# A change to a kernel

A Trainium2 kernel in Tile. Each change is traced through the code before it is run; then its result is given, and at the end why.

## The inputs

From the reference program:

~~~python
kernel_name = 'mk_adj_resnorm_d4_adj_256_d8f031'
~~~

The reference program's inputs, by name, type and shape:

~~~text
x: float32 [32, 512, 256]
adj: float32 [32, 512, 512]
L0_gnn_eps: float32 [1]
L0_gnn_W1: float32 [256, 512]
L0_gnn_b1: float32 [512]
L0_gnn_W2: float32 [512, 256]
L0_gnn_b2: float32 [256]
L1_gnn_W: float32 [256, 256]
L1_gnn_b: float32 [256]
L1_gnn_alpha: float32 []
L2_gnn_W_rel: float32 [256, 256]
L2_gnn_b_rel: float32 [256]
L2_gnn_W_root: float32 [256, 256]
L2_gnn_ln_gamma: float32 [256]
L2_gnn_ln_beta: float32 [256]
L3_gnn_epsilon: float32 []
L3_gnn_W1: float32 [256, 1024]
L3_gnn_b1: float32 [1024]
L3_gnn_rms_weight: float32 [1024]
L3_gnn_W2: float32 [1024, 256]
L3_gnn_b2: float32 [256]
~~~

## The kernel

This version passes the check below.

~~~python
from contextlib import ExitStack
from dataclasses import dataclass, field
import concourse.bass as bass
import concourse.tile as tile
from concourse import mybir
from concourse.masks import make_identity
from concourse._compat import with_exitstack
F32 = mybir.dt.float32
AF = mybir.ActivationFunctionType
ALU = mybir.AluOpType
P = 128
LN_EPS = 1e-5
RMS_EPS = 1e-6
def span(ap):
    n = 1
    for d in ap.shape[1:]:
        n *= d
    return n
def in_psum(x):
    return isinstance(x, Part) and x.room.pool.psum
def matmul_time(n):
    return (0.223 if n <= 128 else 0.003 + n * 0.00167), 0.163
def flip_time(n):
    return 0.001 + n * 0.00085, 0.163
def vector_time(n):
    return 0.06 + n * 0.00106, 0.085
def stats_time(n):
    return 0.095 + n * 0.00092, 0.082
def scalar_time(n):
    return 0.19 + n * 0.00078, 0.1
def gpsimd_time(n):
    return 0.15 + n * 0.0024, 0.05
def power_time(n):
    return 0.37 + n * 0.158, 0.04
def move_time(kbytes):
    return kbytes / 370, 2.8
def spread_time():
    return 0.6, 6.0
HAND = dict(tensor=0.25, vector=0.13, scalar=0.13, gpsimd=0.18, sync=0.2)
RULES = [
    (period, pace, last, near)
    for period, pace in ((30, 1), (60, 1), (76, 1), (76, 2), (84, 2), (90, 3), (1000, 1))
    for last in (20,)
    for near in (0, 1, 2, 4, 8)
]
class Pool:
    def __init__(self, tiles, grain, spare, psum):
        self.tiles, self.grain, self.spare, self.psum = tiles, grain, spare, psum
        self.clear()
    def clear(self):
        self.rooms = [None] * len(self.tiles)
    def free(self):
        return sorted(
            (0.0 if r is None else r.until, i)
            for i, r in enumerate(self.rooms)
            if r is None or not r.left
        )
class Room:
    def __init__(self, pool):
        self.pool = pool
        self.uses = 0
        self.clear()
    def clear(self):
        self.index = None
        self.left = self.uses
        self.until = 0.0
class Part:
    def __init__(self, room, model=None, steps=()):
        self.room, self.steps = room, steps
        self.model = room.pool.tiles[0] if model is None else model
        self.shape = self.model.shape
    def then(self, step):
        return Part(self.room, step(self.model), (*self.steps, step))
    def __getitem__(self, i):
        return self.then(lambda v: v[i])
    def shaped(self, *shape):
        n = 1
        for d in shape:
            n *= d
        names = "abcd"[: len(shape)]
        kw = dict(zip(names, shape))
        return self.then(
            lambda v: v[:, 0:n].rearrange(f"p ({' '.join(names)}) -> p {' '.join(names)}", **kw)
        )
    def strided(self, offset, *dims):
        return self.then(
            lambda v: bass.AP(
                tensor=v.tensor, offset=v.offset + offset, ap=[list(v.ap[0]), *map(list, dims)]
            )
        )
    def spread(self, *shape):
        return self.then(lambda v: v.to_broadcast(list(shape)))
    def place(self):
        v = self.room.pool.tiles[self.room.index]
        for step in self.steps:
            v = step(v)
        return v
@dataclass
class Op:
    graph: int
    rank: tuple
    ways: dict
    port: set
    rooms: list = field(default_factory=list)
    behind: int = 0
    then: list = field(default_factory=list)
    start: float = 0.0
    way: str = ""
class Plan:
    def __init__(self, nc, flight):
        self.nc = nc
        self.flight = flight
        self.ops = []
        self.graph = 0
        self.writer, self.readers = {}, {}
    def grains(self, x):
        part = isinstance(x, Part)
        key, ap = (x.room, x.model) if part else (x.tensor.name, x)
        grain = x.room.pool.grain if part else P
        starts = [ap.offset]
        dims = list(ap.ap)[1:]
        for step, n in dims[:-1]:
            starts = [s + step * i for s in starts for i in range(n)] if step else starts
        step, n = dims[-1]
        return {
            (key, g)
            for s in starts
            for g in range(s // grain, (s + step * (n - 1)) // grain + 1)
        }
    def add(self, ways, out, ins, ordered=None, port=()):
        me = len(self.ops)
        op = Op(self.graph, (self.graph, me), ways, port)
        self.ops.append(op)
        before, results = set(), set()
        writes = self.grains(out) if out is not None else set()
        if ordered is not None:
            writes = writes | {(ordered, "order")}
        reads = set().union(*(self.grains(x) for x in ins)) if ins else set()
        for g in reads:
            if g in self.writer:
                results.add(self.writer[g])
        for g in reads - writes:
            self.readers.setdefault(g, []).append(me)
        for g in writes:
            if g in self.writer:
                before.add(self.writer[g])
            before.update(self.readers.pop(g, ()))
            self.writer[g] = me
        before = (before | results) - {me}
        for i in before:
            self.ops[i].then.append((me, i in results))
        op.behind = len(before)
        for x in (out, *ins):
            if isinstance(x, Part) and x.room not in op.rooms:
                op.rooms.append(x.room)
                x.room.uses += 1
    def do(self, out, *ways, ordered=None):
        ins = []
        port = set()
        for e, method, _, args, kw in ways:
            tiles = [x for x in (*args, *kw.values()) if isinstance(x, (bass.AP, Part))]
            ins += tiles
            if e == "gpsimd" and kw.get("op") != ALU.pow or e == "vector" and not (
                method.startswith("bn_") or any(in_psum(x) for x in tiles)
            ):
                port.add(e)
        def issue(engine, method, args, kw):
            def put(x):
                return x.place() if isinstance(x, Part) else x
            getattr(getattr(self.nc, engine), method)(
                put(out), *(put(x) for x in args), **{k: put(x) for k, x in kw.items()}
            )
        self.add(
            {
                e: (times, lambda e=e, m=method, args=args, kw=kw: issue(e, m, args, kw))
                for e, method, times, args, kw in ways
            },
            out, ins, ordered, port,
        )
    def move(self, engine, out, src, times, inward=True):
        def issue():
            getattr(self.nc, engine).dma_start(
                *(x.place() if isinstance(x, Part) else x for x in (out, src))
            )
        self.add({engine: (times, issue)}, out if inward else None, [] if inward else [src])
    def needs(self, pace, near):
        work, need = {}, []
        dist=[20.0]*len(self.ops)
        for op in self.ops:
            t = op.ways.get("tensor")
            need.append(work.get(op.graph, 0.0) * pace if t else 1e3)
            if t:
                work[op.graph] = work.get(op.graph, 0.0) + t[0][0]
        for i in range(len(self.ops) - 1, -1, -1):
            op = self.ops[i]
            cost = min(sum(w[0]) for w in op.ways.values()) + 0.1
            for n, _ in op.then:
                if self.ops[n].graph == op.graph:
                    need[i] = min(need[i], need[n] - cost)
                    if "tensor" in self.ops[n].ways: dist[i]=0.0
                    else: dist[i]=min(dist[i], dist[n]+cost)
        for i, op in enumerate(self.ops):
            if "tensor" not in op.ways:
                need[i] += near * min(dist[i],20)
        return need
    def best(self):
        rule = min(RULES, key=lambda rule: self.order(*rule)[0])
        return self.order(*rule)[1]
    def order(self, period, pace, last, near):
        final = max(op.graph for op in self.ops) - self.flight + 1
        rank = [
            (min(op.graph, final) * period + max(op.graph - final, 0) * last + need, i)
            for i, (op, need) in enumerate(zip(self.ops, self.needs(pace, near)))
        ]
        behind = [op.behind for op in self.ops]
        ready = [dict.fromkeys(op.ways, 0.0) for op in self.ops]
        left = {}
        for op in self.ops:
            left[op.graph] = left.get(op.graph, 0) + 1
            for r in op.rooms:
                r.clear()
                r.pool.clear()
        free = dict.fromkeys(("tensor", "vector", "scalar", "gpsimd", "sync"), 0.0)
        oldest, port = 0, 0.0
        can_start = {i for i, n in enumerate(behind) if not n}
        done = []
        while can_start:
            while oldest in left and not left[oldest]:
                oldest += 1
            room_at = {}
            def rooms_free(op):
                count = {}
                for r in op.rooms:
                    if r.index is None:
                        count[r.pool] = count.get(r.pool, 0) + 1
                at = 0.0
                for pool, n in count.items():
                    if pool not in room_at:
                        room_at[pool] = pool.free()
                    n += pool.spare[min(op.graph - oldest, len(pool.spare) - 1)]
                    if op.graph - oldest >= self.flight or n > len(room_at[pool]):
                        return None
                    at = max(at, room_at[pool][n - 1][0])
                return at
            best = {}
            for i in can_start:
                op = self.ops[i]
                wait = rooms_free(op)
                if wait is None:
                    continue
                at = {
                    e: max(free[e], wait, ready[i][e], port if e in op.port else 0.0)
                    for e in op.ways
                }
                way = min(at, key=lambda e: at[e] + sum(op.ways[e][0]))
                best.setdefault(way, []).append((at[way], rank[i], i))
            if not best:
                return 1e12, None
            t, engine = min((min(c)[0], e) for e, c in best.items())
            _, _, i = min((r, s, i) for s, r, i in best[engine] if s <= t + 1e-6)
            op = self.ops[i]
            op.start, op.way = t, engine
            busy, tail = op.ways[engine][0]
            free[engine] = t + busy
            if engine in op.port:
                port = t + busy + tail
            for r in op.rooms:
                if r.index is None:
                    r.index = r.pool.free()[0][1]
                    r.pool.rooms[r.index] = r
                r.left -= 1
                r.until = max(r.until, t + busy + tail + 0.1)
            left[op.graph] -= 1
            for n, result in op.then:
                behind[n] -= 1
                for e in ready[n]:
                    if e != engine or e != "tensor" and result:
                        ready[n][e] = max(ready[n][e], t + busy + tail + HAND[e])
                if not behind[n]:
                    can_start.add(n)
            can_start.remove(i)
            done.append(op)
        return max(op.start for op in done), done
@with_exitstack
def tile_gnn_stack(ctx: ExitStack, tc: tile.TileContext, a: dict, out: bass.AP):
    nc = tc.nc
    B, N, D = a["x"].shape
    NC = N // P
    DC = D // P
    HID0 = a["L0_gnn_W1"].shape[1]
    HID3 = a["L3_gnn_W1"].shape[1]
    FC0 = HID0 // P
    FC3 = HID3 // P
    HC = NC // 2
    TH = N // 2
    FH = FC3 // 2
    FLIGHT, ROOMS, SMALL = 3, 34, 12
    const = ctx.enter_context(tc.tile_pool(name="const", bufs=1))
    work = ctx.enter_context(tc.tile_pool(name="work", bufs=1))
    psum = ctx.enter_context(tc.tile_pool(name="psum", bufs=1, space=bass.MemoryType.PSUM))
    plan = Plan(nc, FLIGHT)
    def pool(kind, name, n, size, grain, spare):
        return Pool(
            [kind.tile([P, size], F32, tag=f"{name}{i}", name=f"{name}{i}") for i in range(n)],
            grain, spare, kind is psum,
        )
    banks = pool(psum, "ps", 8, N, N, (0, 2, 2))
    rooms = pool(work, "room", ROOMS, NC * D, P, (0, 6, 10))
    smalls = pool(work, "few", SMALL, 64, 4, (0, 2, 4))
    def vector(method, n, *args, **kw):
        return "vector", method, vector_time(n), args, kw
    def gpsimd(method, n, *args, **kw):
        return "gpsimd", method, gpsimd_time(n), args, kw
    def scalar(func, n, x, **kw):
        return "scalar", "activation", scalar_time(n), (x,), dict(func=func, **kw)
    def mm(o, lhsT, rhs, first, last):
        kw = dict(start=first, stop=last, skip_group_check=True)
        way = "tensor", "matmul", matmul_time(rhs.shape[-1]), (lhsT, rhs), kw
        plan.do(o, way, ordered=o.room)
    def flip(o, x):
        plan.do(o, ("tensor", "transpose", flip_time(P), (x, ident), {}), ordered=o.room)
    def act(o, x, func, **kw):
        plan.do(o, scalar(func, span(o), x, **kw))
    def copy(o, x):
        plan.do(o, scalar(AF.Copy, span(o), x), vector("tensor_copy", span(o), x))
    def both(method, o, x, y, engines):
        plan.do(o, *(e(method, span(o), x, y) for e in engines))
    def add(o, x, y, *engines):
        both("tensor_add", o, x, y, engines or (vector,))
    def sub(o, x, y, *engines):
        both("tensor_sub", o, x, y, engines or (vector,))
    def mul(o, x, y):
        both("tensor_mul", o, x, y, (vector,))
    def ts(o, x, s1, s2, op0, op1=None):
        kw = dict(op0=op0) if op1 is None else dict(op0=op0, op1=op1)
        plan.do(o, vector("tensor_scalar", span(o), x, s1, s2, **kw))
    def stt(o, x, s, y, op0, op1):
        plan.do(o, vector("scalar_tensor_tensor", span(o), x, s, y, op0=op0, op1=op1))
    def inv_sqrt(o, x):
        n = span(o)
        plan.do(
            o, ("gpsimd", "tensor_tensor", power_time(n), (x, mhalf[:, 0:n]), dict(op=ALU.pow))
        )
    def room(*shape):
        return Part(Room(rooms)).shaped(*shape)
    def small(*shape):
        return Part(Room(smalls)).shaped(*shape)
    def bank(*shape):
        return Part(Room(banks)).shaped(*shape)
    def tok():
        return room(NC, D)
    def half(t, h):
        return t[:, h * HC : (h + 1) * HC]
    class Wide:
        def __init__(self, n):
            self.n = n
            self.rooms = [room(2, N) for _ in range(n // 2)]
        def chunk(self, f):
            return self.rooms[f // 2][:, f % 2, :]
        def pair(self, f):
            return self.rooms[f // 2]
    def constant(name, shape):
        return const.tile(shape, F32, tag=name, name=name)
    def row(name):
        v = a[name]
        t = constant(name, [P, v.shape[0]])
        plan.move("scalar", t, v.partition_broadcast(P), spread_time())
        return t
    def col(name):
        v = a[name]
        t = constant(name + "_c", [P, v.shape[0] // P])
        plan.move("scalar", t, v.rearrange("(c p) -> p c", p=P), spread_time())
        return t
    def weight(name):
        w = a[name]
        t = constant(name, [P, w.shape[0] // P, w.shape[1]])
        size = w.shape[0] * w.shape[1] / 256
        plan.move("sync", t, w.rearrange("(c p) f -> p c f", p=P), move_time(size))
        return t
    ctx.enter_context(nc.allow_non_contiguous_dma(reason="small vectors, once"))
    ident = constant("ident", [P, P])
    make_identity(nc, ident)
    ones = constant("ones", [P, 1])
    nc.vector.memset(ones, 1.0)
    mhalf = constant("mhalf", [P, 2 * NC])
    nc.vector.memset(mhalf, -0.5)
    def seven(x, y, z, product, take, put):
        product("m1", x, True)
        t1 = take(x, 0, 0, 0)
        product("m5", z, True)
        t5 = take(z, 1, 1, 1)
        product("m2", y, True)
        put(y, t1, 0, 0)
        product("m6", x, False)
        t6 = take(x, 0, 1, 2)
        product("m3", z, False)
        put(z, t6, 0, 1)
        product("m7", x, False)
        put(x, t5, 1, 1)
        product("m4", x, False)
        put(x, None, 1, 0)
    def left_sums(left, a21, s):
        sub(s[2], left["m1"], a21, vector, gpsimd)
        add(s[0], a21, left["m4"], vector, gpsimd)
        sub(s[1], s[0], left["m1"], vector, gpsimd)
        sub(s[3], left["m2"], s[1], vector, gpsimd)
        left.update(m5=s[0], m6=s[1], m7=s[2], m3=s[3])
    def right_sums(b11, b12, b21, b22, t):
        sub(t[0], b12, b11)
        sub(t[1], b22, t[0])
        sub(t[2], b22, b12, vector, gpsimd)
        sub(t[3], b21, t[1], vector, gpsimd)
        return dict(m1=b11, m2=b21, m3=b22, m4=t[3], m5=t[0], m6=t[1], m7=t[2])
    def weight_sums(name, a11, a12, a21, a22):
        t = constant(name, [P, 3, *a11.shape[1:]])
        left = dict(m1=a11, m2=a12, m4=a22)
        left_sums(left, a21, (a21, *(t[:, i] for i in range(3))))
        return left
    class Adjacency:
        def __init__(self, b):
            self.halves = [room(HC, N) for _ in range(2)]
            for m in range(NC):
                chunk = self.halves[m // HC][:, m % HC, :]
                plan.move("sync", chunk, a["adj"][b][:, m, :], move_time(P * N / 256))
            a11, a12, a21, a22 = (
                self.halves[j][:, :, i * TH : (i + 1) * TH] for i in range(2) for j in range(2)
            )
            self.left = dict(m1=a11, m2=a12, m4=a22)
            self.a21 = a21
        def sums(self):
            with_diagonal, others = room(HC, 2, TH), room(2, HC, TH)
            s1, s3 = (with_diagonal[:, :, i, :] for i in range(2))
            s2, s4 = (others[:, i] for i in range(2))
            left_sums(self.left, self.a21, (s1, s2, s3, s4))
            self.loops = [
                *(self.halves[j].strided(j * TH, (N + P, HC), (1, P)) for j in range(2)),
                with_diagonal.strided(0, (N + P, HC), (TH, 2), (1, P)),
            ]
            kept = room(4 * HC, P)
            self.plain = [
                kept[:, 0:HC], kept[:, HC : 2 * HC],
                kept[:, 2 * HC :].then(lambda v: v.rearrange("p (k s) n -> p k s n", s=2)),
            ]
            for d, o in zip(self.plain, self.loops):
                plan.do(d, gpsimd("tensor_copy", span(o), o), scalar(AF.Copy, span(o), o))
        def restore(self):
            for d, o in zip(self.plain, self.loops):
                plan.do(o, gpsimd("tensor_copy", span(o), d), scalar(AF.Copy, span(o), d))
        def with_loops(self, loop):
            for d, o in zip(self.plain, self.loops):
                wide = loop.unsqueeze(1)
                if len(o.shape) == 4:
                    wide = wide.unsqueeze(1)
                add(o, d, wide.to_broadcast(list(o.shape)), gpsimd, vector)
        def row_sums(self):
            rows = room(N)
            s1, a11, a12 = self.left["m5"], self.left["m1"], self.left["m2"]
            add(rows[:, TH:N], s1[:, 0, :], s1[:, 1, :], gpsimd, vector)
            add(rows[:, 0:TH], a11[:, 0, :], a11[:, 1, :], gpsimd, vector)
            for k in range(HC):
                add(rows[:, 0:TH], rows[:, 0:TH], a12[:, k, :], gpsimd, vector)
            return rows
    def aggregate(x, adjacency):
        aT = room(DC, N)
        blocks = [
            x[:, j * HC : (j + 1) * HC, k * P : (k + 1) * P] for j in range(2) for k in range(2)
        ]
        t = room(4, HC, P)
        right = right_sums(*blocks, [t[:, i] for i in range(4)])
        parts = room(4, TH)
        def product(m, ps, first):
            for k in range(HC):
                mm(ps, right[m][:, k, :], adjacency.left[m][:, k, :], first and k == 0, k == HC - 1)
        def take(ps, i, k, n):
            copy(parts[:, n, :], ps)
            return parts[:, n, :]
        def put(ps, t, i, k):
            o = aT[:, k, i * TH : (i + 1) * TH]
            if t is None:
                copy(o, ps)
            else:
                add(o, ps, t)
        seven(*(bank(TH) for _ in range(3)), product, take, put)
        return aT
    def dense_tok(steps, h):
        ps = bank(HC, D)
        for n, (xT, W) in enumerate(steps):
            for i in range(HC):
                c = h * HC + i
                mm(
                    ps[:, i, :], xT[:, c * P : (c + 1) * P], W,
                    n == 0 and i == 0, n == len(steps) - 1,
                )
        return ps
    def column_sums(t):
        ps = bank(N)
        for c in range(NC):
            mm(ps[:, c : c + 1], t[:, c * P : (c + 1) * P], ones, True, True)
        return ps[:, 0:NC]
    class Norm:
        def __init__(self):
            self.r = tok()
            few = small(64)
            cut = lambda at, n: few[:, at : at + n]
            self.st = [cut(6 * c, 6) for c in range(NC)]
            self.mv = cut(24, 2 * NC).then(lambda v: v.rearrange("p (c i) -> p c i", i=2))
            self.ve, self.rstd, self.shift = (cut(32 + 8 * i, 8) for i in range(3))
        def half(self, h):
            for c in range(h * HC, (h + 1) * HC):
                r = self.r[:, c, :]
                plan.do(self.st[c], ("vector", "bn_stats", stats_time(D), (r,), {}))
                plan.do(self.mv[:, c, :], ("vector", "bn_aggr", stats_time(6), (self.st[c],), {}))
        def scales(self, *affine):
            n = len(affine) * NC
            for i, (m, plus) in enumerate(affine):
                o = self.ve[:, i * NC : (i + 1) * NC]
                ts(o, self.mv[:, :, 1], m, plus, ALU.mult, ALU.add)
            inv_sqrt(self.rstd[:, 0:n], self.ve[:, 0:n])
        def scaled(self, i=0):
            y = tok()
            s, shift = (t[:, i * NC : (i + 1) * NC] for t in (self.rstd, self.shift))
            stt(shift, self.mv[:, :, 0], -1.0, s, ALU.mult, ALU.mult)
            for c in range(NC):
                r, scale = self.r[:, c, :], s[:, c : c + 1]
                plan.do(
                    y[:, c, :],
                    vector(
                        "tensor_scalar", D, r, self.mv[:, c, 0:1], scale,
                        op0=ALU.subtract, op1=ALU.mult,
                    ),
                    scalar(AF.Identity, D, r, scale=scale, bias=shift[:, c : c + 1]),
                )
            return y
    def plus_row(x, r):
        y = tok()
        for c in range(NC):
            add(y[:, c, :], x[:, c, :], r, gpsimd)
        return y
    def fold_norm(W, name):
        ps = bank(N)[:, 0:D]
        for k in range(DC):
            mm(ps, be_2[:, k : k + 1].to_broadcast([P, P]), W[:, k, :], k == 0, k == DC - 1)
        shift = constant(name, [P, D])
        copy(shift, ps)
        for k in range(DC):
            ts(W[:, k, :], W[:, k, :], g_2[:, k : k + 1], None, ALU.mult)
        return shift
    def load_x(b):
        x = tok()
        plan.move("sync", x, a["x"][b].rearrange("(p c) d -> p c d", c=NC), move_time(N * D / 256))
        return x
    def layer0(x, adjacency):
        adjacency.sums()
        adjacency.with_loops(loop0)
        aT = aggregate(x, adjacency)
        adjacency.restore()
        xb = plus_row(x, b2_0)
        h1 = Wide(FC0)
        for f in range(FC0):
            ps = bank(N)
            for k in range(DC):
                mm(ps, W1_0[:, k, f * P : (f + 1) * P], aT[:, k, :], k == 0, k == DC - 1)
            act(h1.chunk(f), ps, AF.Relu, bias=b1_0[:, f : f + 1])
        norm = Norm()
        for h in range(2):
            ps = dense_tok([(h1.chunk(k), W2_0[:, k, :]) for k in range(FC0)], h)
            add(half(norm.r, h), ps, half(xb, h))
            norm.half(h)
        norm.scales((1.0, LN_EPS))
        return norm.scaled()
    def layer1(x, adjacency):
        rows = adjacency.row_sums()
        aT = aggregate(x, adjacency)
        rs = small(NC)
        ts(rs, column_sums(rows), 1.0, None, ALU.mult)
        v, neg, s = tok(), tok(), tok()
        norm = Norm()
        for h in range(2):
            ps = dense_tok([(aT[:, k, :], W_1[:, k, :]) for k in range(DC)], h)
            for i in range(HC):
                c = h * HC + i
                stt(v[:, c, :], b_1, rs[:, c : c + 1], ps[:, i, :], ALU.mult, ALU.add)
            act(half(neg, h), half(v, h), AF.Relu, scale=-1.0)
            stt(half(s, h), half(neg, h), nalpha, half(x, h), ALU.mult, ALU.add)
            stt(half(norm.r, h), half(v, h), 0.0, half(s, h), ALU.max, ALU.add)
            norm.half(h)
        norm.scales((1.0 + LN_EPS, LN_EPS * LN_EPS), (0.25, 0.25 * LN_EPS))
        h = norm.scaled(0)
        xx = norm.scaled(1)
        u = tok()
        for c in range(NC):
            stt(u[:, c, :], shift_rel, rs[:, c : c + 1], shift_2, ALU.mult, ALU.add)
        return h, xx, u
    def layer2(h, xx, u, adjacency):
        aT = aggregate(h, adjacency)
        hT = Wide(DC)
        for j in range(DC):
            ps = bank(N)
            for c in range(NC):
                flip(ps[:, c * P : (c + 1) * P], h[:, c, j * P : (j + 1) * P])
            copy(hT.chunk(j), ps)
        t = tok()
        norm = Norm()
        for h in range(2):
            ps = dense_tok(
                [(hT.chunk(k), Wroot[:, k, :]) for k in range(DC)]
                + [(aT[:, k, :], Wrel[:, k, :]) for k in range(DC)], h,
            )
            add(half(t, h), ps, half(u, h))
            stt(half(norm.r, h), half(t, h), 0.0, half(xx, h), ALU.max, ALU.add)
            norm.half(h)
        adjacency.with_loops(loop3)
        norm.scales((1.0, LN_EPS))
        x = norm.scaled()
        return x, plus_row(x, b2_3)
    def layer3(x, xb, adjacency, b):
        aT = aggregate(x, adjacency)
        hT, acc, t = Wide(FC3), room(N), room(4, TH)
        right = right_sums(
            *(aT[:, k, j * TH : (j + 1) * TH] for k in range(2) for j in range(2)),
            [t[:, i, :] for i in range(4)],
        )
        for f0 in range(0, FH, 2):
            parts = [room(2, 2, TH) for _ in range(2)]
            def product(m, ps, first):
                for i in range(2):
                    w = A1_3[m][:, (f0 + i) * P : (f0 + i + 1) * P]
                    mm(ps[:, i, :], w, right[m], first and i == 0, True)
            def take(ps, i, j, n):
                t = parts[n // 2][:, n % 2]
                shifted(t, ps, i)
                return t
            def shifted(o, ps, i):
                for e in range(2):
                    f = i * FH + f0 + e
                    act(o[:, e, :], ps[:, e, :], AF.Identity, bias=b1_3[:, f : f + 1])
            def put(ps, t, i, j):
                f = i * FH + f0
                o = hT.pair(f)[:, :, j * TH : (j + 1) * TH]
                if t is None:
                    shifted(o, ps, i)
                else:
                    add(o, ps, t)
                if i != j:
                    sq = room(2, N)
                    act(sq, hT.pair(f), AF.Square)
                    if f == 0:
                        add(acc, sq[:, 0, :], sq[:, 1, :], vector, gpsimd)
                    else:
                        add(acc, acc, sq[:, 0, :], vector, gpsimd)
                        add(acc, acc, sq[:, 1, :], vector, gpsimd)
            seven(*(bank(2, TH) for _ in range(3)), product, take, put)
        few = small(2, NC)
        ve, rstd = few[:, 0, :], few[:, 1, :]
        ts(ve, column_sums(acc), 1.0 / HID3, RMS_EPS, ALU.mult, ALU.add)
        inv_sqrt(rstd, ve)
        pr = bank(N)
        for c in range(NC):
            flip(pr[:, c * P : (c + 1) * P], rstd[:, c : c + 1].spread(P, P))
        t1, t2, t4 = (room(FH, TH) for _ in range(3))
        for q in range(0, FH, 2):
            for f in (q, q + 1, FH + q, FH + q + 1):
                mul(hT.chunk(f), hT.chunk(f), pr)
                act(hT.chunk(f), hT.chunk(f), AF.Silu, scale=w_3[:, f : f + 1])
            b11, b12 = (hT.pair(q)[:, :, j * TH : (j + 1) * TH] for j in range(2))
            b22 = hT.pair(FH + q)[:, :, TH:N]
            t1q, t2q = t1[:, q : q + 2], t2[:, q : q + 2]
            sub(t1q, b12, b11)
            sub(t2q, b22, t1q)
            sub(b12, b22, b12, vector, gpsimd)
            sub(t4[:, q : q + 2], hT.pair(FH + q)[:, :, 0:TH], t2q, vector, gpsimd)
        norm = Norm()
        parts = room(4, HC, P)
        def block(t, i, j):
            return t[:, j * HC : (j + 1) * HC, i * P : (i + 1) * P]
        def factor(m, k):
            if m in ("m4", "m5", "m6"):
                return dict(m4=t4, m5=t1, m6=t2)[m][:, k, :]
            f = k if m in ("m1", "m7") else FH + k
            j = 0 if m in ("m1", "m2") else 1
            return hT.chunk(f)[:, j * TH : (j + 1) * TH]
        def product(m, ps, first):
            for k in range(FH):
                for i in range(HC):
                    mm(
                        ps[:, i, :], factor(m, k)[:, i * P : (i + 1) * P], A2_3[m][:, k, :],
                        first and i == 0 and k == 0, k == FH - 1,
                    )
        def take(ps, i, j, n):
            add(parts[:, n], ps, block(xb, i, j))
            return parts[:, n]
        def put(ps, t, i, j):
            add(block(norm.r, i, j), ps, block(xb, i, j) if t is None else t)
            if i == 1:
                norm.half(j)
        seven(*(bank(HC, P) for _ in range(3)), product, take, put)
        norm.scales((1.0, LN_EPS))
        y = norm.scaled()
        place = out[b].rearrange("(p c) d -> p c d", c=NC)
        plan.move("sync", place, y, move_time(N * D / 256), inward=False)
    eps0 = row("L0_gnn_eps")
    x = load_x(0)
    adjacency = Adjacency(0)
    one_eps0 = constant("one_eps0", [P, 1])
    ts(one_eps0, eps0, 1.0, None, ALU.add)
    loop0 = constant("loop0", [P, P])
    ts(loop0, ident, one_eps0, None, ALU.mult)
    W1_0 = weight("L0_gnn_W1")
    b1_0 = col("L0_gnn_b1")
    b2_0 = row("L0_gnn_b2")
    W2_0 = weight("L0_gnn_W2")
    alpha = row("L1_gnn_alpha")
    nalpha = constant("nalpha", [P, 1])
    ts(nalpha, alpha, -1.0, None, ALU.mult)
    W_1 = weight("L1_gnn_W")
    b_1 = row("L1_gnn_b")
    x = layer0(x, adjacency)
    Wrel = weight("L2_gnn_W_rel")
    Wroot = weight("L2_gnn_W_root")
    b_2 = row("L2_gnn_b_rel")
    g_2 = col("L2_gnn_ln_gamma")
    be_2 = col("L2_gnn_ln_beta")
    shift_rel = fold_norm(Wrel, "shift_rel")
    shift_2 = fold_norm(Wroot, "shift_2")
    add(shift_2, shift_2, b_2)
    h = layer1(x, adjacency)
    W1_3 = weight("L3_gnn_W1")
    W2_3 = weight("L3_gnn_W2")
    b1_3 = col("L3_gnn_b1")
    w_3 = col("L3_gnn_rms_weight")
    b2_3 = row("L3_gnn_b2")
    eps3 = row("L3_gnn_epsilon")
    loop3 = constant("loop3", [P, P])
    ts(loop3, ident, eps3, None, ALU.mult)
    H = HID3 // 2
    A1_3 = weight_sums(
        "A1_3", *(W1_3[:, k, i * H : (i + 1) * H] for i in range(2) for k in range(2))
    )
    A2_3 = weight_sums(
        "A2_3",
        *(W2_3[:, k * FH : (k + 1) * FH, i * P : (i + 1) * P] for i in range(2) for k in range(2)),
    )
    layer3(*layer2(*h, adjacency), adjacency, 0)
    for b in range(1, B):
        plan.graph = b
        x, adjacency = load_x(b), Adjacency(b)
        h = layer1(layer0(x, adjacency), adjacency)
        layer3(*layer2(*h, adjacency), adjacency, b)
    with tc.manual_schedule():
        for op in plan.best():
            op.ways[op.way][1]()
_OUT = ((32, 512, 256), "float32")
def kernel(**inputs):
    import numpy as _np
    import concourse.bacc as _bacc
    import concourse.tile as _tile
    from concourse import mybir as _mybir
    from concourse.bass_utils import run_bass_kernel_spmd as _run
    nc = _bacc.Bacc("TRN2", target_bir_lowering=False, num_devices=1)
    arrays, args = {}, {}
    for name, v in inputs.items():
        v = _np.asarray(v)
        if name == "adj":
            b, n, m = v.shape
            v = v.reshape(b, 128, n // 128, 128, m // 128).transpose(0, 3, 4, 2, 1)
            v = v.reshape(b, 128, m // 128, n)
        elif name == "L1_gnn_W":
            v = v.T
        v = _np.ascontiguousarray(v)
        if v.ndim == 0:
            v = v.reshape(1)
        arrays[f"in_{name}_dram"] = v
        args[name] = nc.dram_tensor(
            f"in_{name}_dram", v.shape, _mybir.dt.from_np(v.dtype), kind="ExternalInput"
        ).ap()
    out = nc.dram_tensor(
        "out_0_dram", _OUT[0], _mybir.dt.from_np(_np.dtype(_OUT[1])), kind="ExternalOutput"
    ).ap()
    with _tile.TileContext(nc) as tc:
        tile_gnn_stack(tc, args, out)
    r = _run(nc, [arrays], core_ids=[0])
    return r.results[0]["out_0_dram"]
~~~

## The check

Each version is built for the chip and then run in the instruction-level simulator with its race detector on. The run must end, and the outputs must be finite and agree with the reference within bounds. A version can fail by a data race, a semaphore race, a deadlock, NaN or inf, wrong values, a read of memory that it has not written, or a refusal by the build. The simulator fills memory that was never written with NaN and refuses most reads of bytes that still belong to an earlier tile. Tile gives a tile its slot at its first write; tiles of one tag take their slots in the order in which the code first writes them, while other ready work may be reordered; a deadlock over slots is found when the kernel is built.

## Change 1, to the kernel above

~~~diff
--- before.py
+++ after.py
@@ -9,6 +9,7 @@
 AF = mybir.ActivationFunctionType
 ALU = mybir.AluOpType
 P = 128
+Q = 32
 LN_EPS = 1e-5
 RMS_EPS = 1e-6
 def span(ap):
@@ -380,8 +381,6 @@
     ctx.enter_context(nc.allow_non_contiguous_dma(reason="small vectors, once"))
     ident = constant("ident", [P, P])
     make_identity(nc, ident)
-    ones = constant("ones", [P, 1])
-    nc.vector.memset(ones, 1.0)
     mhalf = constant("mhalf", [P, 2 * NC])
     nc.vector.memset(mhalf, -0.5)
     def seven(x, y, z, product, take, put):
@@ -492,11 +491,19 @@
                     n == 0 and i == 0, n == len(steps) - 1,
                 )
         return ps
-    def column_sums(t):
-        ps = bank(N)
-        for c in range(NC):
-            mm(ps[:, c : c + 1], t[:, c * P : (c + 1) * P], ones, True, True)
-        return ps[:, 0:NC]
+    def column_sums(t, put):
+        few = small(16)
+        plan.do(
+            few,
+            (
+                "vector", "tensor_reduce", vector_time(N), (t.shaped(N // Q, Q),),
+                dict(axis=mybir.AxisListType.X, op=ALU.add, apply_transpose=True),
+            ),
+        )
+        for q in range(1, P // Q):
+            add(few[0:Q], few[0:Q], few[q * Q : (q + 1) * Q])
+        for q in range(P // Q):
+            put(slice(q * Q, (q + 1) * Q), few[0:Q, q :: P // Q])
     class Norm:
         def __init__(self):
             self.r = tok()
@@ -572,7 +579,7 @@
         rows = adjacency.row_sums()
         aT = aggregate(x, adjacency)
         rs = small(NC)
-        ts(rs, column_sums(rows), 1.0, None, ALU.mult)
+        column_sums(rows, lambda p, sums: ts(rs[p], sums, 1.0, None, ALU.mult))
         v, neg, s = tok(), tok(), tok()
         norm = Norm()
         for h in range(2):
@@ -652,7 +659,7 @@
             seven(*(bank(2, TH) for _ in range(3)), product, take, put)
         few = small(2, NC)
         ve, rstd = few[:, 0, :], few[:, 1, :]
-        ts(ve, column_sums(acc), 1.0 / HID3, RMS_EPS, ALU.mult, ALU.add)
+        column_sums(acc, lambda p, sums: ts(ve[p], sums, 1.0 / HID3, RMS_EPS, ALU.mult, ALU.add))
         inv_sqrt(rstd, ve)
         pr = bank(N)
         for c in range(NC):
~~~

### Trace

1. Diff, in order.
 - `Q = 32` is new, the quadrant width.
 - `ones` and its memset are removed (const tag `ones`, [128,1]).
 - `column_sums(t, put)` no longer takes a PSUM bank or issues matmuls. It takes a `small(16)`, one `tensor_reduce` with `apply_transpose`, three adds on partitions 0..31, and four `put` calls on 32 partitions each.
 - layer1 writes `rs[p]`, four partition slices, by `ts`.
 - layer3 writes `ve[p]`, four partition slices, by `ts`.

2. `ones`: its only reader was the matmul in the old `column_sums`, which is gone. No dangling name remains. `ident`, used by the flips, stays. The fewer bank requests only lower pressure on the eight banks. Closed.

3. Do the indices compute the same sums? `t.shaped(16, 32)` views [128,512] as sixteen 32-wide blocks. Taking the transposed reduction as a sum over the 32 partitions of each 32x32 block, `few[32q+p, j]` = sum over k of t[32q+k, 32j+p]. After the adds for q=1,2,3, `few[p, j]` is the full sum of column 32j+p. For q=0 the put takes columns 0,4,8,12; for q=3 it takes 3,7,11,15. So rs[32q+p, c] is the sum of column 128c+32q+p, exactly what `t[:, c*P:(c+1)*P]` against ones gave. The block width matches the Trainium skill's statement on VectorE that its transpose works in 32x32 blocks. Shapes [32,4] to [32,4] agree. The arithmetic is right.

4. Are the adds legal? `add(few[0:Q], few[0:Q], few[q*Q:(q+1)*Q])` is a VectorE tensor_tensor with SBUF inputs starting at partitions 0 and 32, 64, 96. The Trainium skill's VectorE page says that the compiler back end refuses such a pair with NCC_IBIR297, and that a pair in different quadrants can hang with a later instruction. The Tile layer adds waits for the hang case, so it accepts such an instruction. Whether this check reaches that back-end verifier is not shown. A build refusal remains a live second candidate.

5. Does the plan see the dependences of partition slices? The issue order comes from `plan.best()`, built from `grains`: `starts = [ap.offset]`, `dims = list(ap.ap)[1:]`. The partition dim is dropped from `dims`, but a partition slice moves `ap.offset` in flat indexing. A small tile has 64 columns, so slice q starts at 2048q; with grain 4 that is grain 512q. The tensor_reduce writes `few` at offset 0, columns 0..15: grains 0..3. The read `few[32:64]` names grains 512..515, which have no writer. Each add also reads and writes `few[0:Q]`, grains 0..3, so it follows the reduce and the previous add. The three adds are ordered. Closed for `few`.

6. The put reads: `few[0:Q, q::4]` has offset q, step 4, count 4, so grains 0..3. All four puts follow the last add. Their order among themselves does not matter. Closed.

7. The put writes: `rs[p]` for q=0 writes grain 0; for q=1,2,3 it writes grains 512, 1024, 1536. Readers use `rs[:, c : c + 1]`, offset c in 0..3: grain 0. `self.writer` for grain 0 is put 0 only. The same holds for `ve`: `few[:, 0, :]` is grain 0, and `inv_sqrt(rstd, ve)` reads grain 0. Puts 1..3 therefore have an empty `then` list and nothing after them.

8. Does some other rule still issue puts 1..3 before the readers? In `needs`, a non-tensor op starts at `1e3` and is lowered only through `then`; these stay at 1000 plus `near * 20`. They get about the worst rank in their graph, so every ready vector op of nearby graphs goes first. Room accounting only keeps the room held until they run; it does not order them.

9. Even an otherwise idle vector queue, in layer3: put 0 starts at t, busy 0.06+4*0.00106=0.064, tail 0.085. Its operands are all SBUF, so `port` contains vector and `port` becomes t+0.149. Put 1 starts at t+0.149, put 2 at t+0.298, put 3 at t+0.447. `inv_sqrt` is a gpsimd pow, outside `port`, ready at t+0.149+0.18=t+0.329. With gpsimd free it is chosen before put 3. In layer1 the `stt` reading `rs` and PSUM is outside the port and ready at t+0.149+0.13=t+0.279 once its matmul is done, before put 2 and put 3. With 32 graphs and two sites each, some inversion is practically unavoidable.

10. Can Tile repair it? `with tc.manual_schedule()` issues in the plan's order, and Tile's dependences follow traced order. A reader traced before put 3 is not made to wait for it; put 3 becomes a write after the read, properly ordered. So it is not a race but a read of bytes not yet produced.

11. What do those bytes hold? `free()` sorts unused rooms (until 0.0) first, so the first twelve smalls are fresh tiles. Graph 0's `rs` falls among these, and its `ve` probably does. Partitions 96..127 of a fresh `few{i}` were never written, so the read meets NaN fill. Later graphs would read a former occupant's statistics instead: finite wrong values, or NaN from pow of a negative mean.

12. Weighing: the sums and shapes are correct; the plan loses the write-to-read edges for quadrants 1..3. The first effect expected is a read of never-written partitions of `rs` or `ve`, with NaN or wrong values as its later faces. The cross-quadrant add could be refused at build, which ranks second because the printed lines do not show that verifier running. The forecast is a read of unwritten memory.

Verdict before the run: it reads memory that it has not written, or goes out of bounds (chance of passing: 7 in 100).

### Result

The version read memory that it had not written, or went out of bounds.

~~~text
RuntimeError: Attempt to read data for sbuf tensor few1_107 (id: 41) accessed memory that's partially uninitialized
~~~

## Trying a fix

Step 7 already found this fault. `few1_107` is one of the twelve `few{i}` smalls, likely the one holding `rs` or `ve`, read while quadrants 1..3 were unwritten. A repair can give every partition slice the grains of its columns; `grains` is where `few`, `rs` and `ve` all pass.

~~~diff
--- before.py
+++ after.py
@@ -119,5 +119,5 @@
         key, ap = (x.room, x.model) if part else (x.tensor.name, x)
         grain = x.room.pool.grain if part else P
-        starts = [ap.offset]
+        starts = [ap.offset % ap.ap[0][0]]
         dims = list(ap.ap)[1:]
         for step, n in dims[:-1]:
~~~

The remainder by the partition step removes the partition from the offset, so all four puts name grain 0 of `rs` or `ve`. They form a chain of writes and the readers follow the last one. Full-height operands keep their grains. The new edges only lengthen waits and add no rooms. What remains is the meaning of the transposed reduction and the adds across quadrants, whose values this run had not yet confirmed. Chance of passing: 84 in 100.

The patched version passed the check.

The run confirms that the fault is gone and that the sums across quadrants agree with the reference; the patched version was not run on a chip. The patch cures it and keeps the whole change. It adds unneeded order among the four puts, which write disjoint partitions. The forecast's "The new edges only lengthen waits" is false: through `then` they also alter `needs`, so `best` may choose another order.

## Why change 1 failed

The rule comes from the kernel's own code: of the dependences between ops on one room or constant, `order` respects only the edges that `Plan.add` finds through equal grains or an equal `ordered` key, and `manual_schedule` keeps the resulting order. The same `starts` line did no harm before, because `rs` and `ve` were each written whole, with no partition slices. A chip would be harmed too: the wrong order is in the program, and the reader would take leftover bytes (not run).

The trace in hindsight. Step 7 decided it, with steps 9 and 10 giving the order. Step 8 is false in "every ready vector op of nearby graphs goes first": under the rule with period 1000, an op two graphs later ranks at 2000 plus its need, against 1000 plus at most 160. The finding does not need that claim. Step 4 left open a build refusal of the adds across quadrants. The patched version keeps those adds and passes, so this check does not refuse them; NCC_IBIR297 in the compiler back end stays unsettled. Step 11's choice of tile was a probability, which the message does not settle.

To carry over. When a change first reads or writes a tile in partition slices under a hand-built dependence planner, compute the planner's key for each slice and for every other access to the same bytes, and check that they meet.
